# A change to a kernel

A Trainium2 kernel in raw Bass. Each change is traced through the code before it is run; then its result is given, and at the end why.

## The inputs

The reference program's inputs, by name, type and shape:

~~~text
x: float32 [2, 1024, 256]
cond_256: float32 [2, 64]
L0_cond_q_right: float32 [4, 64]
L0_cond_spectral_gate: float32 [1, 1, 1, 64]
L1_cond_Wq: float32 [256, 256]
L1_cond_Wk: float32 [256, 256]
L1_cond_Wv: float32 [256, 256]
L1_cond_Wo: float32 [256, 256]
L1_cond_g1w: float32 [256, 64]
L1_cond_g1b: float32 [256]
L1_cond_b1w: float32 [256, 64]
L1_cond_b1b: float32 [256]
L1_cond_g2w: float32 [256, 64]
L1_cond_g2b: float32 [256]
L1_cond_b2w: float32 [256, 64]
L1_cond_b2b: float32 [256]
L1_cond_gate_w: float32 [1024, 256]
L1_cond_hid_w: float32 [1024, 256]
L1_cond_out_w: float32 [256, 1024]
~~~

## The kernel

This version passes the check below. Parts that the changes do not touch are left out, as marked.

~~~python
import concourse.bass as bass
from concourse import mybir
from contextlib import ExitStack
P = 128
BATCH, SEQ, D = 2, 1024, 256
HEADS, DH = 16, 16
HIDDEN = 1024
QUAT = D // 4
DT = 64
TOK = BATCH * SEQ
NT = TOK // P
CT = 4
CW = CT * P
NCH = NT // CT
BCH = NCH // BATCH
KT = D // P
GH = 4
NG = BATCH * HEADS // GH
LT = SEQ // P
HALF = 512
NHALF = SEQ // HALF
QT = HALF // P
VW = DH + 1
# ... lines 24 to 29 left out
PAIRS = GH // 2
SLOTS = 3
EB = 3
# ... lines 33 to 38 stand in the diff
PARTS = 6
WARMING = 24
COEFS = 39
QEPS, NEPS = 1e-8, 1e-6
def build(nc, xt, cond, coef, wt, gwt, ft, out):
# ... lines 44 to 46 left out
    with ctx:
        def sb(name, shape, dt, scope=None):
            return (scope or ctx).enter_context(nc.sbuf_tensor(name, shape, dt))
        def sem(name):
            return ctx.enter_context(nc.semaphore(name))
        ident = sb("ident", [P, P], f32)
        x1 = sb("x1", [P, NT, D], f32)
        attn = sb("attn", [P, NT, D], f32)
        wo_hi, wo_lo = (sb(f"wo_{s}", [P, KT, D], f32r) for s in ("hi", "lo"))
# ... lines 56 to 84 left out
        xf = sb("xf", [P, KT, CW], f32, scope_p)
# ... lines 86 to 93 left out
        fw_hi = sb("fw_hi", [P, 2, KT, HIDDEN], f32r, scope_b)
        fw_lo = sb("fw_lo", [P, 2, KT, HIDDEN], f32r, scope_b)
        fo_hi = sb("fo_hi", [P, HT, D], f32r, scope_b)
        fo_lo = sb("fo_lo", [P, HT, D], f32r, scope_b)
        at_hi = sb("at_hi", [P, KT, CW], f32r, scope_b)
        at_lo = sb("at_lo", [P, KT, CW], f32r, scope_b)
        xs2 = sb("xs2", [P, CT, D], f32, scope_b)
        yn_f = sb("yn_f", [P, KT, CW], f32, scope_b)
# ... lines 102 to 113 stand in the diff
        scr_max = nc.dram_tensor("scr_max", (NG * NHALF, 2, GH * QT, P), f32, kind="Internal").ap()
        plan, bank_total = {}, [0] * 8
        before = {}
        def plan_tile(key, bank):
            before[key] = bank_total[bank]
            bank_total[bank] += 1
            plan[key] = (len(plan), bank, bank_total[bank])
        def qkv(c):
            return [("QK", c, j) for j in range(4)] + [("V", c, pair) for pair in range(2)]
        NSTEP = NG * NHALF * LT
# ... lines 124 to 126 left out
        WIDE_SLOTS = 3
        HU = GH * QT
# ... lines 129 to 149 left out
        def max_items(step):
            first = HU + LEAD + 2 * step
            return [("max", first), ("max", first + 1)] if first < UNITS else []
        def side_items(step):
# ... lines 154 to 156 left out
            first = HU + LEAD + 2 * step
# ... lines 158 to 165 left out
        for step in range(NSTEP):
# ... lines 167 to 171 left out
        for step in range(WIDE):
# ... lines 173 to 180 left out
        freed_by, turn = {}, {}
        for i, key in enumerate(writes):
# ... lines 183 to 197 left out
        for what in tail:
# ... lines 199 to 216 left out
        for step in prep:
# ... lines 218 to 227 left out
        prep_total = list(bank_total)
        last_use = {}
        for key, (n, _, _) in plan.items():
# ... lines 231 to 241 stand in the diff
                n = step[1]
                if n < len(ffn_units):
                    for name in ("gate", "hid"):
                        plan_tile((name, n), ring_banks[ring[0] % 4])
                        ring[0] += 1
                if n >= OUT_LAG and ffn_units[n - OUT_LAG][1] == HT - 1:
                    for tt in range(CT):
                        plan_tile(("out", ffn_units[n - OUT_LAG][0], tt), tt)
# ... lines 250 to 255 stand in the diff
        x_loaded = [sem(f"x_loaded{c}") for c in range(NCH)]
        f_loaded = sem("f_loaded")
        consts_ready = sem("consts_ready")
        tile_filled = sem("tile_filled")
        evacuated = [sem(f"evacuated{i}") for i in range(8)]
# ... lines 261 to 289 left out
        pv_done = sem("pv_done")
# ... lines 291 to 304 left out
        x12_ready = sem("x12_ready")
        ys_ready = sem("ys_ready")
        yn_hi_ready = sem("yn_hi_ready")
        cut_hi_ready = sem("cut_hi_ready")
        cut_ready = sem("cut_ready")
        fw_hi_ready = sem("fw_hi_ready")
        fw_ready = sem("fw_ready")
        yn_lo_ready = sem("yn_lo_ready")
# ... lines 313 to 318 stand in the diff
        def wait_evacuated(eng, *key):
            eng.wait_ge(evacuated[plan[key][1]], plan[key][2])
        def wait_bank(eng, *key):
            if before[key]:
                eng.wait_ge(evacuated[plan[key][1]], before[key])
        def bank_of(*key):
            return psum[:, plan[key][1], :]
        def free_sem(*key):
            return evacuated[plan[key][1]]
# ... lines 328 to 334 left out
        def wait_freed(eng, *key):
# ... lines 336 to 342 left out
        def wide_slot(s, pair):
            bank = 2 * ((wide_no(s, pair) + 2) % WIDE_SLOTS)
# ... lines 345 to 348 left out
        def gb_col(b, norm, off, kt):
            i = 4 * norm + 2 * off + kt
            return gb[:, b, i:i + 1]
        def wait_h_used(eng, n):
            c, ht = ffn_units[n]
            if ht == HT - 1:
# ... lines 355 to 360 stand in the diff
            if item == ("T", 0):
                wait_evacuated(eng, *item)
            else:
# ... lines 364 to 371 left out
        def spread(n):
            b, half, _, _ = place_of(n)
# ... lines 374 to 377 left out
        def fw_dst(n, part):
# ... lines 379 to 381 left out
            ht = 4 * (r - 4) + 2 * i
# ... lines 383 to 521 left out
        def _(pool):
# ... lines 523 to 534 left out
            def low_weights(i):
                pool.wait_ge(w_hi_ready, i + 1)
                hi, lo = (w_hi[:, i, :, :], w_lo[:, i, :, :]) if i < 3 else (wo_hi[:, :, :], wo_lo[:, :, :])
                nc.gpsimd.tensor_tensor(lo, w_raw[:, i, :, :], hi.bitcast(f32), ALU.subtract).then_inc(w_lo_ready, 1)
            def low_part(c):
                for kt in range(KT):
                    pool.wait_ge(xn_hi_ready, KT * c + kt + 1)
                    nc.gpsimd.tensor_tensor(xn_lo[c % 2][:, kt, :], xf[:, kt, :],
                                            xn_hi[c % 2][:, kt, :].bitcast(f32), ALU.subtract
                                            ).then_inc(xn_lo_ready, 1)
            def inverse_root(norm, c):
                pool.wait_ge(ms_ready, NCH * norm + c + 1)
                t = slice(c * CT, (c + 1) * CT)
                nc.gpsimd.tensor_tensor(inv_rms[:, norm, t], ms[:, norm, t], neg_half[:, :], ALU.pow
                                        ).then_inc(inv_ready, 1)
            def add_residuals(c):
# ... lines 551 to 559 stand in the diff
                    pool.wait_ge(nmax_saved, 16 * n)
                nc.gpsimd.tensor_copy(nmax_t[:, 0, :], nmax_raw[:, :]).then_inc(nmax_hi_ready, 1)
                pool.wait_ge(nmax_hi_ready, n + 1)
                nc.gpsimd.tensor_tensor(nmax_t[:, 1, :], nmax_raw[:, :], nmax_t[:, 0, :].bitcast(f32),
                                        ALU.subtract).then_inc(nmax_split, 1)
            for step in prep:
# ... lines 566 to 573 left out
                elif step[0] == "QK" and not direct(*step[1:]):
# ... lines 575 to 578 left out
                    nc.gpsimd.tensor_tensor(parts[:, 1, :], qk_rest[n % 3][:, :], parts[:, 0, :].bitcast(f32),
                                            ALU.subtract).then_inc(parts_ready, 1)
            def scale_outputs(n):
                b, half, kt, _ = place_of(n)
# ... lines 583 to 596 left out
            for step in range(NSTEP):
# ... lines 598 to 621 left out
                if item in cut_no:
                    n = cut_no[item]
                    wait_e_used(pool, *item)
                    nc.gpsimd.tensor_copy(cut_dst(item, 0), yn_f[:, n % 2, :]).then_inc(cut_hi_ready, 1)
                    pool.wait_ge(cut_hi_ready, n + 1)
                    nc.gpsimd.tensor_tensor(cut_dst(item, 1), yn_f[:, n % 2, :], cut_dst(item, 0).bitcast(f32),
                                            ALU.subtract).then_inc(cut_ready, 1)
            for step in fin:
                if step[0] == "last":
                    scale_outputs(last_half)
                elif step[0] == "SC":
                    inverse_root(1, step[1])
                elif step[0] == "WO" and step[2] == 1:
                    c = step[1]
# ... lines 636 to 648 stand in the diff
            act.dma_start(w_raw[:, 0:2, :, :], wt[:, 0:2, :, :]).then_inc(w_loaded[0], 16)
            def sum_squares(norm, t, src):
                n = norm * NT + t
                if n >= 2:
                    act.wait_ge(squares_done, n - 1)
                nc.scalar.activation(squares[:, n % 2, :], src, ACT.Square, accum_out=sumsq[:, norm, t:t + 1]
                                     ).then_inc(squares_done, 1)
            def square_tokens(c):
                for pair in range(2):
                    wait_filled(act, "L0", c, pair)
                    for i in range(2):
                        sum_squares(0, c * CT + 2 * pair + i, bank_of("L0", c, pair)[:, i * D:(i + 1) * D])
            def norm_affine(norm, c, kt):
# ... lines 662 to 675 stand in the diff
                n, buffer = rest_no.get((c, j)), qk_no[c, j] % PARTS
                wait_filled(act, "QK", c, j)
                if qk_no[c, j] >= PARTS:
                    wait_saved(act, qk_no[c, j] - PARTS)
                scale = 1.0 if j % 2 else DH ** -0.5
                nc.scalar.activation(qk_parts[buffer][:, 0, :], bank_of("QK", c, j), ACT.Copy, scale=scale
                                     ).then_inc(part1_ready, 1)
                if n is not None:
                    if n >= 3:
                        act.wait_ge(parts_ready, n - 2)
                    nc.scalar.activation(qk_rest[n % 3][:, :], bank_of("QK", c, j), ACT.Copy, scale=scale
                                         ).then_inc(free_sem("QK", c, j), 1)
# ... lines 688 to 691 left out
            for step in prep:
                what, rest = step[0], step[1:]
                if what == "W":
                    i = rest[0]
                    act.wait_ge(w_loaded[i // 2], 16)
                    dst = w_hi[:, i, :, :] if i < 3 else wo_hi[:, :, :]
# ... lines 698 to 700 left out
                elif what == "SC" and rest[0] >= DVE_CHUNKS:
# ... lines 702 to 706 left out
                    for i in range(CT):
                        n = c * CT + i
                        last = nc.scalar.activation(xs[c % 2][:, i, :], x1[:, n, :], ACT.Copy,
# ... lines 710 to 737 left out
            def side_item(item):
                act.wait_ge(scores_filled, e_no[item] + 1)
                src = e_bank(*item)
                if item[0] == "T":
                    ins = copy_maxima(item[1], src)
                else:
                    t = item[1] * CT + 2 * item[2]
                    ins = nc.scalar.activation(attn[:, t:t + 2, :], src.rearrange("p (t d) -> p t d", t=2), ACT.Copy)
# ... lines 746 to 748 left out
            for s in range(NSTEP + 1):
                if WIDE <= s < NSTEP:
                    for pair in range(PAIRS):
# ... lines 752 to 754 left out
                        first = GH * (s % (PR // GH)) + 2 * pair
                        nc.scalar.activation(prob[:, first:first + 2, :], wide_slot(s, pair), ACT.Exp
                                             ).then_inc(wide_used, 1)
                elif s < NSTEP:
                    for h in range(GH):
                        act.wait_ge(scores_filled, e_no["S", s, h] + 1)
                        if s >= PR // GH and h == 0:
                            act.wait_ge(pv_done, s - PR // GH + 1)
                        nc.scalar.activation(prob_of(s, *HEAD_ORDER[h]), e_bank("S", s, h), ACT.Exp
                                             ).then_inc(e_used, 1)
                if s and s % LT == 0:
                    o = s // LT - 1
                    act.wait_ge(pv_done, s)
# ... lines 768 to 770 left out
                    nc.scalar.activation(ot[:, :], o_bank(o), ACT.Copy).then_inc(o_copied, 1)
                for item in side_items(s) if s < NSTEP else []:
                    if item[0] != "y_T":
# ... lines 774 to 778 left out
                    act.dma_start(f_raw[:, :, :].rearrange("p a n -> p (a n)"), ft[:, r, :]).then_inc(f_loaded, 16)
            def high_hidden(n):
                wait_evacuated(act, "hid", n)
# ... lines 782 to 787 stand in the diff
                    c = rest[0]
                    act.wait_ge(o_scaled, scaled_before(last_half) + c - BCH)
                    if c > BCH:
                        wait_filled(act, "WO", c - 1, 1)
                    for kt in range(KT):
                        nc.scalar.activation(at_hi[:, kt, :], turned_rows(c, kt), ACT.Copy
                                             ).then_inc(at_hi_ready, 1)
                elif what == "WO":
                    c, pair = rest
                    wait_evacuated(act, "WO", c, pair)
                    for i in range(2):
# ... lines 799 to 804 stand in the diff
                        wait_filled(act, "gate", n)
                        if n >= 2:
                            wait_evacuated(act, "hid", n - 2)
                        nc.scalar.activation(silu_g[n % 2][:, :], bank_of("gate", n), ACT.Silu
                                             ).then_inc(free_sem("gate", n), 1)
                    if 1 <= n <= len(ffn_units):
                        high_hidden(n - 1)
            for tt in (1, 3):
                store(act, NCH - 1, tt, tt + 1)
        @block.vector
        def _(dve):
            steps = [0]
            def link(ins):
                steps[0] += 1
                ins.then_inc(vector_step, 1)
                dve.wait_ge(vector_step, steps[0])
# ... lines 821 to 832 left out
            for k, (a, b, op) in enumerate(((1, 2, ALU.add), (3, 2, ALU.subtract), (1, 3, ALU.subtract),
                                            (2, 1, ALU.subtract))):
                last = nc.vector.tensor_tensor(tmp[:, :, k:k + 1], r(a), r(b), op)
# ... lines 836 to 928 left out
            for s in range(NSTEP):
# ... lines 930 to 936 left out
                if s in norm_steps:
# ... lines 938 to 947 left out
                    dve.wait_ge(squares_done, NT + CT * (c + 1))
                    mean_squares(1, c)
                for item in side_items(s):
                    if item[0] == "y_T":
# ... lines 952 to 956 left out
                        nc.vector.tensor_scalar(yn_f[:, i % 2, :], e_bank(*item), gb_col(b, 1, 0, kt),
                                                gb_col(b, 1, 1, kt), ALU.mult, ALU.add).then_inc(e_used, 1)
                if s in scale_steps:
                    c = scale_steps[s]
# ... lines 961 to 966 stand in the diff
                if what in ("last",):
                    continue
                if what == "at":
                    c = rest[0]
                    for kt in range(KT):
                        dve.wait_ge(at_hi_ready, KT * (c - BCH) + kt + 1)
                        nc.vector.tensor_tensor(at_lo[:, kt, :], turned_rows(c, kt),
                                                at_hi[:, kt, :].bitcast(f32), ALU.subtract).then_inc(at_ready, 1)
                    continue
                if what == "WO":
                    c, pair = rest
                    t = c * CT + 2 * pair
                    wait_filled(dve, "WO", c, pair)
                    nc.vector.tensor_tensor(attn[:, t:t + 2, :], bank_of("WO", c, pair).rearrange("p (t d) -> p t d", t=2),
                                            x1[:, t:t + 2, :], ALU.add).then_inc(free_sem("WO", c, pair), 1)
                    continue
                if what == "SC":
                    c = rest[0]
                    dve.wait_ge(squares_done, NT + CT * (c + 1))
                    mean_squares(1, c)
                    scale_tokens(1, c, attn, xs2, ys_ready)
# ... lines 988 to 995 stand in the diff
                    wait_evacuated(dve, "gate", n)
                    wait_filled(dve, "hid", n)
                    if n >= 2:
                        dve.wait_ge(h_lo_ready, n - 1)
                    nc.vector.tensor_tensor(h_f[n % 2][:, :], bank_of("hid", n), silu_g[n % 2][:, :], ALU.mult
                                            ).then_inc(free_sem("hid", n), 1)
                if n >= OUT_LAG and ffn_units[n - OUT_LAG][1] == HT - 1:
                    c = ffn_units[n - OUT_LAG][0]
                    dve.wait_ge(x12_ready, c + 1)
                    for tt in range(CT):
                        wait_filled(dve, "out", c, tt)
                        nc.vector.tensor_tensor(attn[:, c * CT + tt, :], bank_of("out", c, tt)[:, 0:D],
                                                x1[:, c * CT + tt, :], ALU.add).then_inc(free_sem("out", c, tt), 1)
        @block.tensor
        def _(pe):
            def blocks(dst, srcs):
                for i, src in enumerate(srcs):
                    last = nc.tensor.transpose(dst[:, i * P:(i + 1) * P], src, ident[:, :])
                return last
            def transposes(key, srcs):
                wait_bank(pe, *key)
                blocks(bank_of(*key), srcs).then_inc(tile_filled, 1)
            def y_blocks(kt):
                return [xs2[:, t, kt * P:(kt + 1) * P] for t in range(CT)]
            def project_out(dst, pair):
                for i in range(2):
                    t = slice((2 * pair + i) * P, (2 * pair + i + 1) * P)
                    last = split_product(dst[:, i * D:(i + 1) * D],
# ... lines 1024 to 1034 stand in the diff
                nc.tensor.transpose(psum[:, 7, 0:P], ident[:, :], ident[:, :])
            def qkv_ready(c):
                for kt in range(KT):
                    wait_evacuated(pe, "xs_T", c, kt)
# ... lines 1039 to 1059 left out
            def maxima_pair(u):
# ... lines 1061 to 1070 left out
                for half in range(2):
                    for n in (u, u + 1):
                        last = scores_to_max(("max", n), half)
# ... lines 1074 to 1102 left out
                nc.tensor.matmul(e_bank("S", s, i), k_st[g % SLOTS][rows, pair, kt * P:(kt + 1) * P],
                                 q_st[g % SLOTS][rows, pair, half * HALF:(half + 1) * HALF],
                                 start=True, stop=True).then_inc(scores_filled, 1)
# ... lines 1106 to 1120 left out
            def values(s, part):
                g, kt = s // (NHALF * LT), s % LT
                b, hg = g // (NG // BATCH), g % (NG // BATCH)
                cols = slice(0, HALF) if part is None else slice(part * (HALF // 2), (part + 1) * (HALF // 2))
# ... lines 1125 to 1129 left out
                if kt == 0 and part != 1:
                    if s < WIDE:
                        wait_freed(pe, "O", half)
                    else:
                        pe.wait_ge(o_copied, half)
                for i, (e, pair) in enumerate(HEAD_ORDER):
                    h = 2 * pair + e
                    last = nc.tensor.matmul(o_bank(half)[32 * h:32 * h + VW, cols], v_sb[:, b * LT + kt, hg * GH + h, :],
                                            prob_of(s, e, pair)[:, cols], start=kt == 0 and part != 1,
                                            stop=kt == LT - 1, skip_group_check=True)
                if part != 0:
                    last.then_inc(pv_done, 1)
            def hidden_product(w, name, n):
                c, ht = ffn_units[n]
                cols = slice(ht * P, (ht + 1) * P)
                wait_bank(pe, name, n)
                split_product(bank_of(name, n),
# ... lines 1147 to 1152 stand in the diff
                    c = rest[0]
                    pe.wait_ge(x_loaded[c], 16)
                    for pair in range(2):
                        wait_bank(pe, "L0", c, pair)
                        for i in range(2):
                            t = 2 * pair + i
                            for kt in range(KT):
                                if c == 0 and t == 0:
                                    pe.wait_ge(rot_ready, kt + 1)
                                last = nc.tensor.matmul(bank_of("L0", c, pair)[:, i * D:(i + 1) * D],
                                                        x_t[c % 2][:, kt, t * P:(t + 1) * P], rot[:, kt, :],
                                                        start=kt == 0, stop=kt == KT - 1)
                        last.then_inc(tile_filled, 1)
# ... lines 1166 to 1170 left out
                elif what == "QK":
# ... lines 1172 to 1175 left out
                    hi, lo = xn_hi[c % 2], xn_lo[c % 2]
                    cols = slice((j // 2) * P, (j // 2 + 1) * P)
# ... lines 1178 to 1181 left out
                elif what == "V":
                    c, pair = rest
                    hi, lo = xn_hi[c % 2], xn_lo[c % 2]
                    pe.wait_ge(w_lo_ready, 3)
                    wait_bank(pe, "V", c, pair)
                    for i in range(2):
                        t = slice((2 * pair + i) * P, (2 * pair + i + 1) * P)
                        last = split_product(bank_of("V", c, pair)[:, i * D:(i + 1) * D],
# ... lines 1190 to 1231 left out
            pe.wait_ge(wide_used, wide_no(NSTEP, 0))
            for step in fin:
                what, rest = step[0], step[1:]
                if what == "WO":
                    c, pair = rest
                    pe.wait_ge(at_ready, KT * (c + 1))
                    wait_bank(pe, "WO", c, pair)
                    project_out(bank_of("WO", c, pair), pair).then_inc(tile_filled, 1)
                    continue
                if what == "y_T":
                    c, kt = rest
# ... lines 1243 to 1248 stand in the diff
                if n == 1:
                    pe.wait_ge(o_copied, last_half + 1)
                if n == OUT_LAG:
# ... lines 1252 to 1259 stand in the diff
                if n >= OUT_LAG:
                    m = n - OUT_LAG
                    c, ht = ffn_units[m]
                    pe.wait_ge(h_lo_ready, m + 1)
                    for tt in range(CT):
                        if ht == 0:
                            wait_bank(pe, "out", c, tt)
                        t = slice(tt * P, (tt + 1) * P)
                        ins = split_product(bank_of("out", c, tt)[:, 0:D], [(h_hi[m % 3][:, t], h_lo[m % 3][:, t])],
                                            [(fo_hi[:, ht, :], fo_lo[:, ht, :])], ht == 0, ht == HT - 1)
                        if ht == HT - 1:
                            ins.then_inc(tile_filled, 1)
                    if ht < HT - 1:
                        ins.then_inc(h_used, 1)
def layouts(x, q_right, gate, wq, wk, wv, wo, norm_w, norm_b, cond, gate_w, hid_w, out_w):
    import numpy as _np
    def turned(w):
        rows, cols = w.shape
# ... lines 1278 to 1315 left out
~~~

## The check

Each version is built for the chip and then run in the instruction-level simulator with its race detector on. The run must end, and the outputs must be finite and agree with the reference within bounds. A version can fail by a data race, a semaphore race, a deadlock, NaN or inf, wrong values, a read of memory that it has not written, or a refusal by the build. The simulator fills memory that was never written with NaN and refuses most reads of bytes that still belong to an earlier tile. The race detector takes semaphore waits and drains, with what follows from them, as order. Queue order serves between TensorE's matmuls and transposes, except in the row-tile case below; on another engine it does not order a compute instruction's write after an earlier compute instruction's read, whatever the distance. It also counts as data races, when nothing orders them, two engines on one PSUM bank and 32-partition quadrant, reads included; two matmuls from different row tiles of one tiling mode into one bank and quadrant; and two Pool instructions in which different Q7 cores both read or both write the same 16 partitions, the cores being counted from each operand's start partition. A wait on an engine's compute instruction covers its earlier compute instructions. Most reads of SBUF or PSUM bytes last written under another tensor's name are refused, padding included.

## Change 1, to the kernel above

~~~diff
--- before.py
+++ after.py
@@ -33,6 +33,10 @@
 PR = 8
 LEAD = 12
 HT = HIDDEN // P
+GROUPS = HT // 2
+SUMS = 4
+PRODUCTS = 7
+ADDS = 5
 DVE_CHUNKS = 3
 DVE_NORMS = 2
 DIRECT = 4
@@ -102,12 +106,17 @@
         yn_hi = [sb(f"yn_hi{i}", [P, KT, CW], f32r, scope_b) for i in range(BCH)]
         yn_lo = [sb(f"yn_lo{i}", [P, KT, CW], f32r, scope_b) for i in range(BCH)]
         scope_b.close()
-        yn_hi += [sb(f"yn_hi{i}", [P, KT, CW], f32r) for i in range(BCH, NCH)]
-        yn_lo += [sb(f"yn_lo{i}", [P, KT, CW], f32r) for i in range(BCH, NCH)]
-        silu_g = [sb(f"silu_g{i}", [P, CW], f32) for i in range(2)]
+        silu_g = [sb(f"silu_g{i}", [P, CW], f32) for i in range(4)]
         h_f = [sb(f"h_f{i}", [P, CW], f32) for i in range(2)]
-        h_hi = [sb(f"h_hi{i}", [P, CW], f32r) for i in range(3)]
-        h_lo = [sb(f"h_lo{i}", [P, CW], f32r) for i in range(3)]
+        partial = [sb(f"partial{i}", [P, CW], f32) for i in range(2)]
+        third = sb("third", [P, CW], f32)
+        h_hi = [sb(f"h_hi{i}", [P, CW], f32r) for i in range(4)]
+        h_lo = [sb(f"h_lo{i}", [P, CW], f32r) for i in range(4)]
+        sw_hi, sw_lo = (sb(f"sw_{part}", [P, 2, SUMS, GROUPS, P], f32r) for part in ("hi", "lo"))
+        yn_hi += [sb("yn_hi2", [P, KT, CW], f32r), sb("yn_hi3", [P, 1, CW], f32r)]
+        yn_lo += [sb("yn_lo2", [P, KT, CW], f32r), sb("yn_lo3", [P, 1, CW], f32r)]
+        turn_3 = sb("turn_3", [P, 2, CW], f32r)
+        y_first = sb("y_first", [P, KT, CW], f32)
         psum = ctx.enter_context(nc.psum_tensor("psum", [P, 8, 512], f32))
         scr_qk = nc.dram_tensor("scr_qk", (2, D, COPIES, TOK), f32, kind="Internal").ap()
         scr_rec = nc.dram_tensor("scr_rec", (NG * NHALF, GH, HALF), f32, kind="Internal").ap()
@@ -231,11 +240,14 @@
             if key[0] in ("QK", "V"):
                 last_use[key[1]] = max(last_use.get(key[1], (0, ())), (n, key))
         OUT_LAG = 2
-        ffn_units = [(c, ht) for c in range(NCH) for ht in range(HT)]
+        ffn_units = [(c, ht) for c in range(BCH) for ht in range(HT)]
         fin = ([("F", 0), ("at", 2), ("F", 1), ("F", 2), ("WO", 2, 0), ("WO", 2, 1), ("F", 3), ("SC", 2), ("last",),
                 ("at", 3), ("F", 4), ("F", 5), ("y_T", 2, 0), ("y_T", 2, 1), ("WO", 3, 0), ("WO", 3, 1), ("F", 6),
                 ("SC", 3), ("F", 7), ("y_T", 3, 0), ("y_T", 3, 1)]
-               + [("F", n) for n in range(8, len(ffn_units) + OUT_LAG)])
+               + [step for i in range(2 * SUMS)
+                  for step in [("sum", i // SUMS, i % SUMS)] + ([("turn", i - 2)] if 2 <= i < 6 else []) + [("F", 8 + i)]]
+               + [("F", 16), ("G", 0), ("F", 17), ("H", 0), ("G", 1), ("O", 0, 0, 4), ("H", 1), ("G", 2), ("O", 1, 0, 4),
+                  ("H", 2), ("G", 3), ("O", 2, 0, 2), ("H", 3), ("O", 2, 2, 4), ("O", 3, 0, 4)])
         ring_banks, ring[0] = (6, 4, 5, 7), 0
         for step in fin:
             if step[0] == "F":
@@ -250,6 +262,11 @@
             elif step[0] in ("WO", "y_T"):
                 plan_tile(step, ring_banks[ring[0] % 4])
                 ring[0] += 1
+            elif step == ("O", GROUPS - 1, 0, 4):
+                for c in range(BCH, NCH):
+                    for tt in range(CT):
+                        plan_tile(("out", c, tt), 2 * (c - BCH) + tt // 2)
+        ring_total = list(bank_total)
         coef_loaded = sem("coef_loaded")
         cond_loaded = sem("cond_loaded")
         w_loaded = [sem(f"w_loaded{i}") for i in range(2)]
@@ -313,6 +330,18 @@
         h_hi_ready = sem("h_hi_ready")
         h_lo_ready = sem("h_lo_ready")
         h_used = sem("h_used")
+        sum_made = sem("sum_made")
+        sum_hi_ready = sem("sum_hi_ready")
+        sum_lo_ready = sem("sum_lo_ready")
+        turn_made = sem("turn_made")
+        turn_hi_ready = sem("turn_hi_ready")
+        turn_lo_ready = sem("turn_lo_ready")
+        product_filled = sem("product_filled")
+        first_copied = sem("first_copied")
+        added = sem("added")
+        silu_done = sem("silu_done")
+        h_made = sem("h_made")
+        block_used = sem("block_used")
         stored = sem("stored")
         def wait_filled(eng, *key):
             eng.wait_ge(tile_filled, plan[key][0] + 1)
@@ -355,6 +384,34 @@
                 wait_filled(eng, "out", c, CT - 1)
             else:
                 eng.wait_ge(h_used, c * (HT - 1) + ht + 1)
+        A_BANK, B_BANK, C_BANK, D_BANK = ring_banks
+        BLOCKS = ((1, 1), (0, 0), (1, 0), (0, 1))
+        def h_no(g, k):
+            return len(ffn_units) + len(BLOCKS) * g + k
+        def block_dst(c, tt):
+            return bank_of("out", c, tt)[:, tt % 2 * D:(tt % 2 + 1) * D]
+        def weight(w, g, i, kt):
+            ht = 2 * g + i
+            return [part[:, w, kt, ht * P:(ht + 1) * P] for part in (fw_hi, fw_lo)]
+        def weight_sum(w, g, k):
+            return sw_hi[:, w, k, g, :], sw_lo[:, w, k, g, :]
+        def token_sum(k):
+            out_w = [w[:, :, :].rearrange("p k d -> p (k d)") for w in (wo_hi, wo_lo)]
+            hi, lo = ((at_hi[:, 0, :], at_hi[:, 1, :]), (at_lo[:, 0, :], at_lo[:, 1, :]),
+                      (turn_3[:, 0, :], turn_3[:, 1, :]), out_w)[k]
+            return hi, lo
+        def normed(c, kt):
+            return (yn_f if c == NCH - 1 else y_first)[:, kt, :]
+        def norm_part(part, c, kt):
+            return part[c][:, 0 if c == NCH - 1 else kt, :]
+        spaces = (partial[0], partial[1], third, silu_g[3])
+        def space(i):
+            return spaces[i][:, :].rearrange("p (g c) -> p g c", g=GROUPS)
+        def sum_space(k):
+            return space((1, 3, 0, 2)[k])
+        def turn_space(k):
+            return (y_first[:, 0, :], yn_f[:, 1, :], yn_f[:, 0, :], y_first[:, 1, :])[k]
+        norm_no = {(BCH, 0): 0, (BCH, 1): 1, (NCH - 1, 1): 2}
         def wait_item(eng, *item):
             eng.wait_ge(max_used, max_no[item] + 1)
         def wait_e_used(eng, *item):
@@ -551,9 +608,13 @@
                 t = slice(c * CT, (c + 1) * CT)
                 nc.gpsimd.tensor_tensor(x1[:, t, :], x1[:, t, :], attn[:, t, :], ALU.add).then_inc(x12_ready, 1)
             def low_part2(c, kt):
-                pool.wait_ge(yn_hi_ready, KT * (c - BCH) + kt + 1)
-                nc.gpsimd.tensor_tensor(yn_lo[c][:, kt, :], yn_f[:, kt, :], yn_hi[c][:, kt, :].bitcast(f32),
+                pool.wait_ge(yn_hi_ready, norm_no[c, kt] + 1)
+                nc.gpsimd.tensor_tensor(norm_part(yn_lo, c, kt), normed(c, kt), norm_part(yn_hi, c, kt).bitcast(f32),
                                         ALU.subtract).then_inc(yn_lo_ready, 1)
+            def low_hidden(k, n):
+                pool.wait_ge(h_hi_ready, n + 1)
+                nc.gpsimd.tensor_tensor(h_lo[k][:, :], h_f[n % 2][:, :], h_hi[k][:, :].bitcast(f32),
+                                        ALU.subtract).then_inc(h_lo_ready, 1)
             def split_maxima(n):
                 wait_e_used(pool, "T", n)
                 if n:
@@ -636,13 +697,23 @@
                     for pair in range(2):
                         wait_evacuated(pool, "WO", c, pair)
                     add_residuals(c)
-                elif step[0] == "y_T":
+                elif step[0] == "y_T" and step[1:] in norm_no:
                     low_part2(step[1], step[2])
+                elif step[0] == "sum":
+                    _, w, k = step
+                    pool.wait_ge(sum_hi_ready, SUMS * w + k + 1)
+                    nc.gpsimd.tensor_tensor(sw_lo[:, w, k, :, :], sum_space(k), sw_hi[:, w, k, :, :].bitcast(f32),
+                                            ALU.subtract).then_inc(sum_lo_ready, 1)
+                elif step[0] == "turn":
+                    hi, lo = token_sum(step[1])
+                    pool.wait_ge(turn_hi_ready, step[1] + 1)
+                    nc.gpsimd.tensor_tensor(lo, turn_space(step[1]), hi.bitcast(f32), ALU.subtract
+                                            ).then_inc(turn_lo_ready, 1)
                 elif step[0] == "F" and 1 <= step[1] <= len(ffn_units):
-                    n = step[1] - 1
-                    pool.wait_ge(h_hi_ready, n + 1)
-                    nc.gpsimd.tensor_tensor(h_lo[n % 3][:, :], h_f[n % 2][:, :], h_hi[n % 3][:, :].bitcast(f32),
-                                            ALU.subtract).then_inc(h_lo_ready, 1)
+                    low_hidden((step[1] - 1) % 3, step[1] - 1)
+                elif step[0] == "H":
+                    for k in range(len(BLOCKS)):
+                        low_hidden(k, h_no(step[1], k))
         @block.scalar
         def _(act):
             act.dma_start(x_t[0][:, :, :], xt[0].rearrange("p (k t) -> p k t", k=KT)).then_inc(x_loaded[0], 16)
@@ -662,14 +733,12 @@
                 b = c // BCH
                 key = ("y_T" if norm else "xs_T", c, kt)
                 act.wait_ge(gb_ready, 1)
-                if norm and c == BCH:
+                if norm:
                     act.wait_ge(cut_ready, len(cuts))
-                elif norm:
-                    act.wait_ge(yn_lo_ready, KT * (c - BCH - 1) + kt + 1)
                 elif c:
                     act.wait_ge(xn_lo_ready, KT * (c - 1) + kt + 1)
                 wait_filled(act, *key)
-                nc.scalar.activation((yn_f if norm else xf)[:, kt, :], bank_of(*key), ACT.Identity,
+                nc.scalar.activation(normed(c, kt) if norm else xf[:, kt, :], bank_of(*key), ACT.Identity,
                                      scale=gb_col(b, norm, 0, kt), bias=gb_col(b, norm, 1, kt)
                                      ).then_inc(free_sem(*key), 1)
             def part1(c, j):
@@ -782,6 +851,34 @@
                 if n >= 3:
                     wait_h_used(act, n - 3)
                 nc.scalar.activation(h_hi[n % 3][:, :], h_f[n % 2][:, :], ACT.Copy).then_inc(h_hi_ready, 1)
+            def copy_first(g, w):
+                i = 2 * g + w
+                act.wait_ge(product_filled, PRODUCTS * i + 1)
+                if i < 2:
+                    act.wait_ge(sum_lo_ready, 2 * SUMS)
+                elif w:
+                    act.wait_ge(h_made, len(BLOCKS) * g)
+                else:
+                    act.wait_ge(added, ADDS * (i - 1))
+                nc.scalar.activation(partial[w][:, :], psum[:, A_BANK, :], ACT.Copy).then_inc(first_copied, 1)
+            def gate_silu(g, k):
+                i = 2 * g
+                if BLOCKS[k] == (0, 0):
+                    act.wait_ge(product_filled, PRODUCTS * i + 5)
+                    if g:
+                        act.wait_ge(h_made, len(BLOCKS) * (g - 1) + k + 1)
+                    src = psum[:, A_BANK, :]
+                else:
+                    act.wait_ge(added, ADDS * i + (3, 0, 4, 5)[k])
+                    src = silu_g[k][:, :]
+                nc.scalar.activation(silu_g[k][:, :], src, ACT.Silu).then_inc(silu_done, 1)
+            def high_block(g, k):
+                act.wait_ge(h_made, len(BLOCKS) * g + k + 1)
+                if g:
+                    act.wait_ge(block_used, len(BLOCKS) * (g - 1) + k + 1)
+                else:
+                    wait_filled(act, "out", BCH - 1, CT - 1)
+                nc.scalar.activation(h_hi[k][:, :], h_f[h_no(g, k) % 2][:, :], ACT.Copy).then_inc(h_hi_ready, 1)
             for step in fin:
                 what, rest = step[0], step[1:]
                 if what == "at":
@@ -799,6 +896,23 @@
                         sum_squares(1, c * CT + 2 * pair + i, attn[:, c * CT + 2 * pair + i, :])
                 elif what == "y_T":
                     norm_affine(1, *rest)
+                elif what == "sum":
+                    w, k = rest
+                    act.wait_ge(sum_made, SUMS * w + k + 1)
+                    nc.scalar.activation(sw_hi[:, w, k, :, :], sum_space(k), ACT.Copy).then_inc(sum_hi_ready, 1)
+                elif what == "G":
+                    g = rest[0]
+                    if g == 0:
+                        copy_first(0, 0)
+                    for k in range(len(BLOCKS)):
+                        gate_silu(g, k)
+                elif what == "H":
+                    g = rest[0]
+                    copy_first(g, 1)
+                    for k in range(len(BLOCKS)):
+                        if k == len(BLOCKS) - 1 and g + 1 < GROUPS:
+                            copy_first(g + 1, 0)
+                        high_block(g, k)
                 elif what == "F":
                     n = rest[0]
                     if n < len(ffn_units):
@@ -961,6 +1075,102 @@
                     if c:
                         wait_e_used(dve, "y_T", c - 1, 1)
                     scale_tokens(1, c, attn, xs2, ys_ready)
+            def whole(dst, w, i, kt):
+                hi, lo = (part[:, w, kt, :].rearrange("p (g i c) -> p g i c", g=GROUPS, i=2)[:, :, i, :].bitcast(f32)
+                          for part in (fw_hi, fw_lo))
+                return nc.vector.tensor_tensor(dst, hi, lo, ALU.add)
+            def sum_weights(w, k):
+                s0, s1, s2, s3 = (space(i) for i in range(4))
+                if w == 0 and k == 0:
+                    dve.wait_ge(pv_done, NSTEP)
+                if k == 0:
+                    if w:
+                        dve.wait_ge(sum_lo_ready, SUMS)
+                    whole(s0, w, 1, 0)
+                    link(whole(s1, w, 1, 1))
+                    last = nc.vector.tensor_tensor(s1, s0, s1, ALU.add)
+                elif k == 1:
+                    dve.wait_ge(sum_made, SUMS * w + 1)
+                    link(whole(s2, w, 0, 0))
+                    last = nc.vector.tensor_tensor(s3, s1, s2, ALU.subtract)
+                elif k == 2:
+                    last = nc.vector.tensor_tensor(s0, s2, s0, ALU.subtract)
+                else:
+                    dve.wait_ge(sum_made, SUMS * w + 3)
+                    link(whole(s2, w, 0, 1))
+                    last = nc.vector.tensor_tensor(s2, s2, s3, ALU.subtract)
+                last.then_inc(sum_made, 1)
+            def sum_tokens(k):
+                b11, b12, b21, b22 = y_first[:, 0, :], yn_f[:, 0, :], y_first[:, 1, :], yn_f[:, 1, :]
+                if k == 0:
+                    for c in range(BCH, NCH):
+                        for kt in range(KT):
+                            wait_evacuated(dve, "y_T", c, kt)
+                    dve.wait_ge(yn_lo_ready, len(norm_no))
+                    wait_filled(dve, "WO", NCH - 1, 1)
+                    ins = nc.vector.tensor_tensor(b11, b12, b11, ALU.subtract)
+                elif k == 1:
+                    dve.wait_ge(turn_made, 1)
+                    nc.vector.tensor_tensor(b12, b22, b12, ALU.subtract).then_inc(turn_made, 1)
+                    ins = nc.vector.tensor_tensor(b22, b22, b11, ALU.subtract)
+                elif k == 2:
+                    ins = None
+                else:
+                    dve.wait_ge(turn_made, 3)
+                    ins = nc.vector.tensor_tensor(b21, b21, b22, ALU.subtract)
+                if ins is not None:
+                    ins.then_inc(turn_made, 1)
+                dve.wait_ge(turn_made, (1, 3, 2, 4)[k])
+                nc.vector.tensor_copy(token_sum(k)[0], turn_space(k)).then_inc(turn_hi_ready, 1)
+            def second(i):
+                dve.wait_ge(first_copied, i + 1)
+                dve.wait_ge(product_filled, PRODUCTS * i + 2)
+                nc.vector.tensor_tensor(partial[i % 2][:, :], psum[:, B_BANK, :], partial[i % 2][:, :], ALU.add
+                                        ).then_inc(added, 1)
+                dve.wait_ge(product_filled, PRODUCTS * i + 3)
+                dve.wait_ge(added, ADDS * i + 1)
+                nc.vector.tensor_tensor(third[:, :], psum[:, C_BANK, :], partial[i % 2][:, :], ALU.add).then_inc(added, 1)
+            def add_22(i, dst):
+                dve.wait_ge(product_filled, PRODUCTS * i + 4)
+                dve.wait_ge(added, ADDS * i + 2)
+                nc.vector.tensor_tensor(dst, psum[:, D_BANK, :], third[:, :], ALU.add).then_inc(added, 1)
+            def add_21(i, dst):
+                dve.wait_ge(product_filled, PRODUCTS * i + 6)
+                nc.vector.tensor_tensor(dst, psum[:, C_BANK, :], partial[i % 2][:, :], ALU.add).then_inc(added, 1)
+            def add_12(i, dst):
+                dve.wait_ge(product_filled, PRODUCTS * i + 7)
+                nc.vector.tensor_tensor(dst, psum[:, D_BANK, :], partial[i % 2][:, :], ALU.add).then_inc(added, 1)
+            def hidden(g, k, src):
+                n = h_no(g, k)
+                dve.wait_ge(silu_done, len(BLOCKS) * g + k + 1)
+                dve.wait_ge(h_lo_ready, n - 1)
+                nc.vector.tensor_tensor(h_f[n % 2][:, :], src, silu_g[k][:, :], ALU.mult).then_inc(h_made, 1)
+            def last_hidden(g):
+                dve.wait_ge(added, ADDS * (2 * g + 2))
+                hidden(g, 3, partial[1][:, :])
+            def gate_blocks(g):
+                i = 2 * g
+                second(i)
+                if g:
+                    last_hidden(g - 1)
+                add_22(i, silu_g[0][:, :])
+                add_21(i, silu_g[2][:, :])
+                add_12(i, silu_g[3][:, :])
+            def hidden_blocks(g):
+                i = 2 * g + 1
+                second(i)
+                dve.wait_ge(h_lo_ready, h_no(g, 0) - 1)
+                add_22(i, h_f[0][:, :])
+                dve.wait_ge(added, ADDS * i + 3)
+                hidden(g, 0, h_f[0][:, :])
+                dve.wait_ge(product_filled, PRODUCTS * i + 5)
+                hidden(g, 1, psum[:, A_BANK, :])
+                add_21(i, third[:, :])
+                add_12(i, partial[1][:, :])
+                dve.wait_ge(added, ADDS * i + 4)
+                hidden(g, 2, third[:, :])
+                if g == GROUPS - 1:
+                    last_hidden(g)
             reciprocal_sums(last_half)
             for step in fin:
                 what, rest = step[0], step[1:]
@@ -988,8 +1198,30 @@
                     continue
                 if what == "y_T":
                     c, kt = rest
-                    wait_evacuated(dve, "y_T", c, kt)
-                    nc.vector.tensor_copy(yn_hi[c][:, kt, :], yn_f[:, kt, :]).then_inc(yn_hi_ready, 1)
+                    if (c, kt) in norm_no:
+                        wait_evacuated(dve, "y_T", c, kt)
+                        nc.vector.tensor_copy(norm_part(yn_hi, c, kt), normed(c, kt)).then_inc(yn_hi_ready, 1)
+                    continue
+                if what == "sum":
+                    sum_weights(*rest)
+                    continue
+                if what == "turn":
+                    sum_tokens(rest[0])
+                    continue
+                if what == "G":
+                    gate_blocks(rest[0])
+                    continue
+                if what == "H":
+                    hidden_blocks(rest[0])
+                    continue
+                if what == "O":
+                    if rest[0] == GROUPS - 1:
+                        for c in range(BCH, NCH):
+                            dve.wait_ge(x12_ready, c + 1)
+                            for tt in range(CT):
+                                wait_filled(dve, "out", c, tt | 1)
+                                nc.vector.tensor_tensor(attn[:, c * CT + tt, :], block_dst(c, tt),
+                                                        x1[:, c * CT + tt, :], ALU.add).then_inc(free_sem("out", c, tt), 1)
                     continue
                 n = rest[0]
                 if n < len(ffn_units):
@@ -1024,11 +1256,12 @@
                                          [(at_hi[:, kt, t], at_lo[:, kt, t]) for kt in range(KT)],
                                          [(wo_hi[:, kt, :], wo_lo[:, kt, :]) for kt in range(KT)])
                 return last
-            def split_product(dst, stationary, moving, first=True, last=True):
+            def split_product(dst, stationary, moving, first=True, last=True, check=True):
                 passes = [(s, m) for (sh, sl), (mh, ml) in zip(stationary, moving)
                           for s, m in ((sl, mh), (sh, ml), (sh, mh))]
                 for i, (s, m) in enumerate(passes):
-                    ins = nc.tensor.matmul(dst, s, m, start=first and i == 0, stop=last and i == len(passes) - 1)
+                    ins = nc.tensor.matmul(dst, s, m, start=first and i == 0, stop=last and i == len(passes) - 1,
+                                           skip_group_check=not check)
                 return ins
             pe.wait_ge(consts_ready, 1)
             for _ in range(WARMING):
@@ -1147,6 +1380,59 @@
                               [(fw_hi[:, w, kt, cols], fw_lo[:, w, kt, cols]) for kt in range(KT)],
                               [(yn_hi[c][:, kt, :], yn_lo[c][:, kt, :]) for kt in range(KT)]
                               ).then_inc(tile_filled, 1)
+            def seven_products(g, w):
+                i = 2 * g + w
+                b11, b21 = ((yn_hi[BCH][:, kt, :], yn_lo[BCH][:, kt, :]) for kt in range(KT))
+                b22 = yn_hi[NCH - 1][:, 0, :], yn_lo[NCH - 1][:, 0, :]
+                def product(bank, stationary, moving, fresh):
+                    split_product(psum[:, bank, :], [stationary], [moving], first=fresh, check=False
+                                  ).then_inc(product_filled, 1)
+                if i == 0:
+                    pe.wait_ge(sum_lo_ready, 2 * SUMS)
+                    pe.wait_ge(turn_lo_ready, SUMS)
+                    pe.wait_ge(evacuated[A_BANK], ring_total[A_BANK])
+                elif w:
+                    pe.wait_ge(silu_done, len(BLOCKS) * g + 2)
+                else:
+                    pe.wait_ge(h_made, len(BLOCKS) * (g - 1) + 2)
+                product(A_BANK, weight(w, g, 0, 0), b11, True)
+                if i == 0:
+                    pe.wait_ge(evacuated[B_BANK], ring_total[B_BANK])
+                else:
+                    pe.wait_ge(added, ADDS * (i - 1) + 1)
+                product(B_BANK, weight_sum(w, g, 1), token_sum(1), True)
+                if i == 0:
+                    pe.wait_ge(evacuated[C_BANK], ring_total[C_BANK])
+                else:
+                    pe.wait_ge(added, ADDS * (i - 1) + 4)
+                product(C_BANK, weight_sum(w, g, 2), token_sum(2), True)
+                if i == 0:
+                    pe.wait_ge(evacuated[D_BANK], ring_total[D_BANK])
+                else:
+                    pe.wait_ge(added, ADDS * (i - 1) + 5)
+                product(D_BANK, weight_sum(w, g, 0), token_sum(0), True)
+                pe.wait_ge(first_copied, i + 1)
+                product(A_BANK, weight(w, g, 0, 1), b21, False)
+                pe.wait_ge(added, ADDS * i + 2)
+                product(C_BANK, weight(w, g, 1, 1), token_sum(3), False)
+                pe.wait_ge(added, ADDS * i + 3)
+                product(D_BANK, weight_sum(w, g, 3), b22, False)
+            def block_out(g, k):
+                i, j = BLOCKS[k]
+                pe.wait_ge(h_lo_ready, h_no(g, k) + 1)
+                ht = 2 * g + i
+                final = g == GROUPS - 1 and k >= 2
+                for tt in range(CT):
+                    fresh = g == 0 and k < 2 and tt % 2 == 0
+                    if fresh:
+                        wait_bank(pe, "out", BCH + j, tt)
+                    t = slice(tt * P, (tt + 1) * P)
+                    ins = split_product(block_dst(BCH + j, tt), [(h_hi[k][:, t], h_lo[k][:, t])],
+                                        [(fo_hi[:, ht, :], fo_lo[:, ht, :])], fresh, final, check=False)
+                    if final:
+                        ins.then_inc(tile_filled, 1)
+                if not final:
+                    ins.then_inc(block_used, 1)
             for step in prep:
                 what, rest = step[0], step[1:]
                 if what == "L0":
@@ -1243,6 +1529,13 @@
                     pe.wait_ge(ys_ready, c + 1)
                     transposes(("y_T", c, kt), y_blocks(kt))
                     continue
+                if what in ("G", "H"):
+                    seven_products(rest[0], 0 if what == "G" else 1)
+                    continue
+                if what == "O":
+                    for k in range(*rest[1:]):
+                        block_out(rest[0], k)
+                    continue
                 if what != "F":
                     continue
                 n = rest[0]
@@ -1252,8 +1545,6 @@
                     pe.wait_ge(max_used, len(max_no))
                 if n < len(ffn_units):
                     c, ht = ffn_units[n]
-                    if ht == 0 and c >= BCH:
-                        pe.wait_ge(yn_lo_ready, KT * (c - BCH + 1))
                     if n:
                         hidden_product(0, "gate", n)
                     hidden_product(1, "hid", n)
~~~

### Trace

1. Hunks in order.
- Constants GROUPS=4, SUMS=4, PRODUCTS=7, ADDS=5.
- SBUF: four silu_g, partial x2, third, four h_hi/h_lo, sw_hi/sw_lo, yn_hi2/3 and yn_lo2/3 (chunk 3 keeps one kt), turn_3, y_first.
- Plan: ffn_units covers chunks 0-1 only (16 units). New steps sum, turn, G, H, O; "out" tiles of chunks 2-3 go to banks 0-3.
- Twelve new semaphores.
- Helpers: block_dst, weight, token_sum, spaces, norm_no.
- Pool: low_part2 by norm_no, low_hidden, sum and turn low parts.
- ScalarE: norm_affine into normed, copy_first, gate_silu, high_block, sum high parts.
- VectorE: sum_weights, sum_tokens, second/add_*, hidden, final adds.
- TensorE: split_product gains check; seven_products in banks 6,4,5,7; block_out.

2. Is the seven-product algebra right? With A = weights [i][kt] and B = tokens [kt][chunk], sum_weights gives s1=A21+A22, s3=s1-A11, s0=A11-A21, s2=A12-s3; sum_space (1,3,0,2) selects them. sum_tokens gives T1=B12-B11, T3=B22-B12, T2=B22-T1 and B21-T2. Bank A holds A11·B11, then adds A12·B21, which is C11. B = S2·T2, C = S3·T3, D = S1·T1. Then partial=P1+B, third=C+partial, D+third=C22. C gains A22·(B21-T2), giving C21; D gains S4·B22, giving C12. The signs agree with Winograd's form, and BLOCKS matches the silu_g indices 0..3.

3. PSUM accumulation. `product(A_BANK, weight(w, g, 0, 1), b21, False)` has start=False after a full-bank product in A. The Trainium skill on PSUM says a matmul without first_mm adds where the bit is set, and a ScalarE read does not change the bits, so P1 stays and P2 is added. Out blocks: for g=0, tt=0 and tt=2 start fresh on banks 0 and 1 (chunk 2), 2 and 3 (chunk 3). tt=1 writes cols 256-511 with the bits clear, hence overwrites. k=2,3 then accumulate. Values are sound.

4. Bank hand-over. At i=0 bank A waits `ring_total`. At i=1 (g=0, w=1) it waits silu_done 2, the silu that read A. At i=2 it waits h_made 2, the VectorE read of A. Bank B waits added 5(i-1)+1; C waits +4; D waits +5. Adding P2 into A waits first_copied i+1. Adding into C waits added 5i+2, after third was read out of C; adding into D waits 5i+3. No two engines meet on a bank here.

5. sum_weights. At w=0, k=0, s0 and s1 are written; link waits on the second, which covers the first. k=1 waits sum_made 1, then links s2 and makes s3. k=2 writes s0, whose reader (k=0) was covered by sum_made 1. k=3 overwrites s2; its readers are k=1 and k=2, and `dve.wait_ge(sum_made, SUMS * w + 3)` covers both. At w=1, sum_lo_ready 4 means Pool is through with all four spaces and ScalarE before it. The weights fw_hi/fw_lo were used by TensorE through ht=7, and VectorE waited on that tile, so their writers are behind. Operands are [P,4,128] on both sides, fp32, same start partition. Nothing open here.

6. sum_tokens, k=0. y_T is evacuated for both chunks, yn_lo_ready 3 covers Pool's reads and VectorE's own copies from y_first and yn_f[:,1], and WO 3,1 filled frees at_hi, at_lo and wo. `ins = ...(b11, b12, b11)` increments turn_made to 1, and the copy into at_hi[:,0] waits for 1. Closed.

7. sum_tokens, k=1. The lines are:
`dve.wait_ge(turn_made, 1)`
`nc.vector.tensor_tensor(b12, b22, b12, ALU.subtract).then_inc(turn_made, 1)`
`ins = nc.vector.tensor_tensor(b22, b22, b11, ALU.subtract)`.
The first reads b22 = yn_f[:,1,:] over [P,512]. The second writes exactly those bytes. What lies between them? No link and no wait: the then_inc only raises turn_made to 2, and nothing waits for 2 before the second instruction. The next wait, `(1, 3, 2, 4)[k]` = 3, comes after both. Both instructions have only turn_made 1 behind them. Under the check, queue order on VectorE does not order a write after an earlier read. The Trainium skill on VectorE describes the DRAIN only as a start-to-start gap, not a fence. This write-after-read is unordered on every schedule. It is a race even though the values would probably come out right.

8. Remaining turns. k=2 waits 2 (3 already passed) and copies yn_f[:,0]. k=3 waits turn_made 3, overwrites b21 = y_first[:,1], and waits 4. Pool's low parts follow turn_hi_ready. These close.

9. hidden_blocks has a similar place. `add_21(i, third[:, :])` reads partial[1]; `add_12(i, partial[1][:, :])` writes it. add_12 waits product_filled 7i+7, and TensorE's seventh product waits only added 5i+3, while add_21 makes 5i+4. No wait reaches add_21's read. A second unordered write after read, at i=1,3,5,7. In gate_blocks add_12 writes silu_g[3] instead, so it does not arise there.

10. Does third suffer the same? hidden(g,2) reads it, and the next second(i) writes it after `added` 5i+1, an increment of a later VectorE instruction that covers the earlier read. h_f: hidden waits h_lo_ready n-1, so unit n-2 is split by Pool. Closed.

11. Deadlock for g=0: VectorE's second(0) needs first_copied 1, which ScalarE gives after product 1 and sum_lo_ready 8. At H, ScalarE's copy_first(1,0) precedes its fourth high_block and needs product_filled 15 and added 5, both produced without that high_block: hidden k=3 of g runs after second(i+1), which needs only copy_first from ScalarE. At g=3 last_hidden runs directly. No cycle. Space: growth is about 50 KiB; the base allocations are left out, so no total can be formed.

12. Forecast: arithmetic, banks and semaphore counts hold. The certain fault met first is the overwrite of yn_f[:,1,:] in turn 1 without a wait after its reader, with partial[1] in hidden_blocks as a second case. A build refusal for space stays possible but unsupported. The race detector is expected to report a data race.

Verdict before the run: it fails with a data race (chance of passing: 6 in 100).

### Result

The version passed the check.

## Why change 1 passed

A near version failed with a data race:

~~~text
PsumBankConflict: PSUM bank conflict (core 0): PE WRITE(psum) and the earlier DVE READ(psum) both use PSUM bank 0, partitions 0-31, and nothing orders them: the earlier instruction is DVE instruction #487 and engine PE is only synchronized with DVE instructions through #486.
Prior Instruction I-3565 : DVE TensorTensor wait:S[tile_filled]>=90 out=[dt.float32@attn_set+2048:[[4096, 128], [1, 256]]] in=[dt.float32@psum_set:[[4096, 128], [1, 256]], dt.float32@x1_set+2048:[[4096, 128], [1, 256]]] op=AluOpType.add  update:S[evacuated0]++1
[cut]
~~~

From that version to this one:

~~~diff
--- before.py
+++ after.py
@@ -266,5 +266,5 @@
                 for c in range(BCH, NCH):
                     for tt in range(CT):
-                        plan_tile(("out", c, tt), tt)
+                        plan_tile(("out", c, tt), 2 * (c - BCH) + tt // 2)
         ring_total = list(bank_total)
         coef_loaded = sem("coef_loaded")
@@ -389,4 +389,6 @@
         def h_no(g, k):
             return len(ffn_units) + len(BLOCKS) * g + k
+        def block_dst(c, tt):
+            return bank_of("out", c, tt)[:, tt % 2 * D:(tt % 2 + 1) * D]
         def weight(w, g, i, kt):
             ht = 2 * g + i
@@ -1218,7 +1220,6 @@
                             dve.wait_ge(x12_ready, c + 1)
                             for tt in range(CT):
-                                wait_filled(dve, "out", c, tt)
-                                cols = slice((c - BCH) * D, (c - BCH + 1) * D)
-                                nc.vector.tensor_tensor(attn[:, c * CT + tt, :], psum[:, tt, cols],
+                                wait_filled(dve, "out", c, tt | 1)
+                                nc.vector.tensor_tensor(attn[:, c * CT + tt, :], block_dst(c, tt),
                                                         x1[:, c * CT + tt, :], ALU.add).then_inc(free_sem("out", c, tt), 1)
                     continue
@@ -1423,9 +1424,9 @@
                 final = g == GROUPS - 1 and k >= 2
                 for tt in range(CT):
-                    fresh = g == 0 and k == 0
+                    fresh = g == 0 and k < 2 and tt % 2 == 0
                     if fresh:
-                        wait_bank(pe, "out", BCH, tt)
+                        wait_bank(pe, "out", BCH + j, tt)
                     t = slice(tt * P, (tt + 1) * P)
-                    ins = split_product(psum[:, tt, j * D:(j + 1) * D], [(h_hi[k][:, t], h_lo[k][:, t])],
+                    ins = split_product(block_dst(BCH + j, tt), [(h_hi[k][:, t], h_lo[k][:, t])],
                                         [(fo_hi[:, ht, :], fo_lo[:, ht, :])], fresh, final, check=False)
                     if final:
~~~

The easiest place to break is the last evacuation. In the final group, `block_out` fills chunk 2 at k=2 and chunk 3 at k=3, while VectorE already adds chunk 2 to `x1`.

The near version planned both chunks at bank `tt` and split them by columns. Its message names DVE #487 reading bank 0, columns 0 to 255, beside `x1_set+2048`: index 8, so chunk 2, tt 0. The PE write is likely the k=3 block for chunk 3, which nothing held back.

Here `plan_tile(("out", c, tt), 2 * (c - BCH) + tt // 2)` gives chunk 2 banks 0 and 1, and chunk 3 banks 2 and 3. Two token tiles still share a bank, so `wait_filled(dve, "out", c, tt | 1)` waits for the second one before either is read. The accumulate bits follow: `fresh = g == 0 and k < 2 and tt % 2 == 0` clears each bank once, and the odd tile overwrites where bits are clear. `wait_bank` on the even tile covers the bank's earlier reader.

The message names only the shared bank and partitions; that disjoint columns of one bank and quadrant still collide is stated in the Trainium skill on PSUM.

On a chip. No chip run of this version is shown, and a pass in the simulator leaves that open.

The trace in hindsight. Step 7 was the false finding, and step 9 repeated it; the passing version contains both sequences. The missing waits were counted correctly: nothing reaches the first reader of `b22`, nor `add_21` reading `partial[1]`. What went unchecked is that both later writers work in place: `tensor_tensor(b22, b22, b11, ...)` and `add_12(i, partial[1][:, :])` read the very bytes they write. Likely the detector lets the writer's own read stand for the earlier read on that engine; no message shows this, and the stated rule taken literally points the other way. So "certain" was too strong. The Trainium skill gives a measured VectorE hazard for read-after-write.

No step visited the final `what == "O"` evacuation. Step 4 cleared only banks 6, 4, 5 and 7, and step 3 only the accumulate flags. The `tt | 1` wait and the bank formula were printed and would have closed it.

To carry over. When output tiles are packed into shared PSUM banks, check for each evacuating read that every write to that bank, other columns included, is finished or held. Treat an unwaited same-engine overwrite by an in-place instruction as uncertain, not as a sure race report.
